# A change to a kernel

A Trainium2 kernel in raw Bass. Each change is traced through the code before it is run; then its result is given, and at the end why.

## The reference

~~~python
import numpy as np
import jax
import jax.numpy as jnp
def _softmax(x, axis=-1):
    return jax.nn.softmax(x, axis=axis)
def _gelu(x):
    return jax.nn.gelu(x, approximate=True)
def _silu(x):
    return jax.nn.silu(x)
def _sigmoid(x):
    return jax.nn.sigmoid(x)
def _layernorm(x, axis=-1, eps=1e-05):
    m = jnp.mean(x, axis=axis, keepdims=True)
    v = jnp.var(x, axis=axis, keepdims=True)
    return (x - m) / jnp.sqrt(v + eps)
def _scatter_add(tgt, idx, src, axis=0):
    return tgt.at[idx].add(src)
def _segment_sum(src, seg, n):
    return jax.ops.segment_sum(src, seg, n)
kernel_name = 'mk_xattn_ffn_d1_seqx_r8_0c244f'
def setup_inputs(seed: int=0):
    np.random.seed(seed)
    _w = jnp.asarray
    def _rec_inputs():
        import jax
        import jax.numpy as jnp
        _rk = jax.random.key(seed)
        x = -0.0002928 + 1 * jax.random.normal(jax.random.fold_in(_rk, 1), (4, 256, 128), jnp.float32)
        _lenS = 256 - jax.random.randint(jax.random.fold_in(_rk, 7), (4,), 0, max(1, 256 // 4) + 1, jnp.int32)
        _lenS2 = 64 - jax.random.randint(jax.random.fold_in(_rk, 8), (4,), 0, max(1, 64 // 4) + 1, jnp.int32)
        _ctx_1024P = jax.random.normal(jax.random.fold_in(_rk, 11), (4, 16, 128), jnp.float32)
        _ctx_1024c = jax.random.dirichlet(jax.random.fold_in(_rk, 511), 0.3 * jnp.ones((16,), jnp.float32), (4, 64))
        _ctx_1024t = jnp.einsum('bsk,bkd->bsd', _ctx_1024c, _ctx_1024P)
        _ctx_1024t = _ctx_1024t * jax.lax.rsqrt(jnp.mean(jnp.square(_ctx_1024t)) + 1e-12) * 0.953939
        ctx_1024 = -1.39393e-06 + 0.999914 * (_ctx_1024t + 0.3 * jax.random.normal(jax.random.fold_in(_rk, 611), (4, 64, 128), jnp.float32))
        _validS = jnp.arange(256)[None, :] < _lenS[:, None]
        _validS2 = jnp.arange(64)[None, :] < _lenS2[:, None]
        _causal = jnp.tril(jnp.ones((256, 256), dtype=bool))
        mask_BxS2_bk0 = jnp.logical_not(jnp.broadcast_to(_validS2[:, :], (4, 64)))
        return (x, ctx_1024, mask_BxS2_bk0)
    x, ctx_1024, mask_BxS2_bk0 = _rec_inputs()
    def _L0_xattn_setup():
        import jax, jax.numpy as jnp
        import numpy as np
        B, TQ, TK, D, H = (2, 256, 256, 128, 16)
        HD = D // H
        NUM_PAD = 32
        key = jax.random.key(seed)
        ks = jax.random.split(key, 8)
        s = 0.02
        q = jax.random.normal(ks[0], (B, TQ, D), dtype=jnp.float32)
        kv = jax.random.normal(ks[1], (B, TK, D), dtype=jnp.float32)
        key_padding_mask = jnp.broadcast_to(jnp.arange(TK) >= TK - NUM_PAD, (B, TK))
        Wq = jax.random.normal(ks[2], (D, D), dtype=jnp.float32) * s
        bq = jax.random.normal(ks[3], (D,), dtype=jnp.float32) * s
        Wkv = jax.random.normal(ks[4], (D, 2 * D), dtype=jnp.float32) * s
        bkv = jax.random.normal(ks[5], (2 * D,), dtype=jnp.float32) * s
        Wo = jax.random.normal(ks[6], (D, D), dtype=jnp.float32) * s
        bo = jax.random.normal(ks[7], (D,), dtype=jnp.float32) * s
        return {'q': q, 'kv': kv, 'key_padding_mask': key_padding_mask, 'Wq': Wq, 'bq': bq, 'Wkv': Wkv, 'bkv': bkv, 'Wo': Wo, 'bo': bo}
    _L0_xattn_all = _L0_xattn_setup()
    _L0_xattn_in = {k: v for k, v in _L0_xattn_all.items() if k in ('Wq', 'bq', 'Wkv', 'bkv', 'Wo', 'bo')}
    del _L0_xattn_all
    def _L0_ffn_setup():
        import jax, jax.numpy as jnp
        import numpy as np
        B, S, F, E, K = (4, 128, 128, 8, 2)
        H = 4 * F
        key = jax.random.key(seed)
        ks = jax.random.split(key, 7)
        def xavier(k, shape):
            fan_in, fan_out = (shape[-2], shape[-1])
            scale = jnp.sqrt(6.0 / (fan_in + fan_out))
            return jax.random.uniform(k, shape, jnp.float32, -scale, scale)
        return {'x': jax.random.normal(ks[0], (B, S, F), jnp.float32), 'Wg': xavier(ks[1], (F, E)), 'bg': jnp.zeros((E,), jnp.float32), 'W1': xavier(ks[2], (E, F, H)), 'b1': jnp.zeros((E, H), jnp.float32), 'W2': xavier(ks[3], (E, H, F)), 'b2': jnp.zeros((E, F), jnp.float32)}
    _L0_ffn_all = _L0_ffn_setup()
    _L0_ffn_in = {k: v for k, v in _L0_ffn_all.items() if k in ('Wg', 'bg', 'W1', 'b1', 'W2', 'b2')}
    del _L0_ffn_all
    return {'x': x, 'ctx_1024': ctx_1024, 'mask_BxS2_bk0': mask_BxS2_bk0, 'L0_xattn_Wq': _L0_xattn_in['Wq'], 'L0_xattn_bq': _L0_xattn_in['bq'], 'L0_xattn_Wkv': _L0_xattn_in['Wkv'], 'L0_xattn_bkv': _L0_xattn_in['bkv'], 'L0_xattn_Wo': _L0_xattn_in['Wo'], 'L0_xattn_bo': _L0_xattn_in['bo'], 'L0_ffn_Wg': _L0_ffn_in['Wg'], 'L0_ffn_bg': _L0_ffn_in['bg'], 'L0_ffn_W1': _L0_ffn_in['W1'], 'L0_ffn_b1': _L0_ffn_in['b1'], 'L0_ffn_W2': _L0_ffn_in['W2'], 'L0_ffn_b2': _L0_ffn_in['b2']}
def reference(x, ctx_1024, mask_BxS2_bk0, L0_xattn_Wq, L0_xattn_bq, L0_xattn_Wkv, L0_xattn_bkv, L0_xattn_Wo, L0_xattn_bo, L0_ffn_Wg, L0_ffn_bg, L0_ffn_W1, L0_ffn_b1, L0_ffn_W2, L0_ffn_b2):
    import jax
    import jax.numpy as jnp
    def _L0_xattn_ref(q, kv, key_padding_mask, Wq, bq, Wkv, bkv, Wo, bo):
        import jax, jax.numpy as jnp
        import numpy as np
        B, TQ, TK, D, H = (2, 256, 256, 128, 16)
        HD = D // H
        NUM_PAD = 32
        Bc, Tq, Dm = q.shape
        Tk = kv.shape[1]
        scale = HD ** (-0.5)
        Q = (q @ Wq + bq).reshape(Bc, Tq, H, HD).transpose(0, 2, 1, 3)
        KV = (kv @ Wkv + bkv).reshape(Bc, Tk, 2, H, HD).transpose(2, 0, 3, 1, 4)
        K, V = (KV[0], KV[1])
        attn = jnp.einsum('bhqd,bhkd->bhqk', Q, K) * scale
        attn = jnp.where(key_padding_mask[:, None, None, :], -jnp.inf, attn)
        attn = jax.nn.softmax(attn, axis=-1)
        out = jnp.einsum('bhqk,bhkd->bhqd', attn, V)
        out = out.transpose(0, 2, 1, 3).reshape(Bc, Tq, Dm)
        return out @ Wo + bo
    def _L0_ffn_ref(x, Wg, bg, W1, b1, W2, b2):
        import jax, jax.numpy as jnp
        import numpy as np
        B, S, F, E, K = (4, 128, 128, 8, 2)
        H = 4 * F
        gate_probs = jax.nn.softmax(x @ Wg + bg, axis=-1)
        k = K
        _, top_idx = jax.lax.top_k(gate_probs, k)
        expert_mask = jax.nn.one_hot(top_idx, gate_probs.shape[-1], dtype=gate_probs.dtype).sum(-2)
        selected = gate_probs * expert_mask
        selected = selected / (selected.sum(-1, keepdims=True) + 1e-08)
        h = jax.nn.gelu(jnp.einsum('bsf,efh->bseh', x, W1) + b1)
        expert_out = jnp.einsum('bseh,ehf->bsef', h, W2) + b2[None, None]
        return jnp.einsum('bsef,bse->bsf', expert_out, selected)
    x = x + _L0_xattn_ref(_layernorm(x, axis=-1), ctx_1024, mask_BxS2_bk0, L0_xattn_Wq, L0_xattn_bq, L0_xattn_Wkv, L0_xattn_bkv, L0_xattn_Wo, L0_xattn_bo)
    x = x + _L0_ffn_ref(_layernorm(x, axis=-1), L0_ffn_Wg, L0_ffn_bg, L0_ffn_W1, L0_ffn_b1, L0_ffn_W2, L0_ffn_b2)
    return x
_drawn_inputs = setup_inputs
def setup_inputs(seed=0):
    import zlib
    import numpy as np
    out = dict(_drawn_inputs(seed))
    spreads = {'L0_ffn_bg': (0.0, 0.1), 'L0_ffn_b1': (0.0, 0.1), 'L0_ffn_b2': (0.0, 0.1)}
    factors = {'L0_xattn_Wq': 29.052, 'L0_xattn_bq': 200.0, 'L0_xattn_bkv': 5.775}
    for name, (base, spread) in spreads.items():
        noise = np.random.default_rng([zlib.crc32(name.encode()), seed]).standard_normal(out[name].shape)
        drawn = base * np.exp(spread * noise) if base else spread * noise
        out[name] = jnp.asarray(drawn.astype(out[name].dtype))
    for name, factor in factors.items():
        out[name] = (out[name] * factor).astype(out[name].dtype)
    return out
~~~

## The kernel

This version passes the check below. Parts that the changes do not touch are left out, as marked.

~~~python
from contextlib import ExitStack
import concourse.bass as bass
from concourse import mybir
F32 = mybir.dt.float32
F32R = mybir.dt.float32r
U8 = mybir.dt.uint8
I32 = mybir.dt.int32
U32 = mybir.dt.uint32
ALU = mybir.AluOpType
ACT = mybir.ActivationFunctionType
AX = mybir.AxisListType
P = 128
# ... lines 13 to 15 left out
def build(nc, x, ctx_in, mask, Wq, bq, Wkv, bkv, Wo, bo, Wg, bg, W1, b1, W2, b2, out):
    B, S, D = x.shape
    SK = ctx_in.shape[1]
    E, _, HID = W1.shape
    T = B * S // P
    TB = S // P
    NH = 2
    TH = T // NH
    HT = TH * P
    BH = B // NH
    HC = HID // P
    HD = D // HEADS
    SCALE = float(HD) ** -0.5
    G = 4
# ... lines 30 to 32 left out
    EXT = 96
# ... lines 34 to 36 left out
    with ExitStack() as stack:
        def sb(name, shape, dt=F32):
            return stack.enter_context(nc.sbuf_tensor(name, shape, dt))
        def sem(name):
            return stack.enter_context(nc.semaphore(name))
        bank = [stack.enter_context(nc.psum_tensor(f"bank{i}", [P, 512], F32)) for i in range(8)]
# ... lines 43 to 47 left out
        wg_sb = sb("wg_sb", [P, E])
# ... lines 49 to 51 left out
        R2, RQ, RK, NR = NB1, NB1 + E, NB1 + E + G, NB1 + E + 2 * G
        bias_rows = sb("bias_rows", [NR, P])
        warm = sb("warm", [P, 1])
        bias_cols = sb("bias_cols", [P, NR])
# ... lines 56 to 60 left out
        ident = sb("ident", [P, P])
# ... lines 62 to 88 left out
        x1 = sb("x1", [P, T, D])
        mv2 = sb("mv2", [P, T, 2])
        rstd2 = sb("rstd2", [P, T])
        x2n = xn
        x2T = xnT[:].rearrange("p h q -> p (h q)")
        x2T_hi = sb("x2T_hi", [P, T * P], F32R)
        x2T_lo = sb("x2T_lo", [P, T * P], F32R)
        logit = sb("logit", [P, T, E])
# ... lines 97 to 106 left out
        selT = sb("selT", [2 * E, NH, HT], F32R)
        w_hi = sb("w_hi", [P, 2, 2, HID], F32R)
        w_lo = sb("w_lo", [P, 2, 2, HID], F32R)
        RING = 4
        hid = probs_mem[:, 0:RING * HT].rearrange("p (r q) -> p r q", r=RING)
        part = probs_mem[:, RING * HT:(RING + 2) * HT].rearrange("p (r q) -> p r q", r=2)
# ... lines 113 to 115 left out
        sel_now = sb("sel_now", [P, NH, HT])
        acc = sb("acc", [P, NH, HT])
        b1_now = sb("b1_now", [P, 2, HC])
        pick_now = sb("pick_now", [2 * E, 2, P], F32R)
        y_out = x_sb
# ... lines 121 to 129 left out
        pick_ready = sem("pick_ready")
# ... lines 131 to 137 left out
        ones_ready = sem("ones_ready")
        own_ready = sem("own_ready")
        biasT_done, bias_ready = sem("biasT_done"), sem("bias_ready")
        ctxT_done, ctxT_ready = sem("ctxT_done"), sem("ctxT_ready")
        k_done, k_hi, k_lo = (sem(n) for n in ("k_done", "k_hi", "k_lo"))
# ... lines 143 to 150 left out
        pv_done, sums_ready, attn_ready = sem("pv_done"), sem("sums_ready"), sem("attn_ready")
        proj_done, x1_ready = sem("proj_done"), sem("x1_ready")
        var2, rstd2_ready, x2n_ready = sem("var2"), sem("rstd2_ready"), sem("x2n_ready")
        x2T_done, x2T_ready, x2hi_ready, x2lo_ready = (sem(n) for n in ("x2T_done", "x2T_ready", "x2hi_ready", "x2lo_ready"))
        gate_done, logit_ready, prob_exp, sel_ready = (sem(n) for n in ("gate_done", "logit_ready", "prob_exp", "sel_ready"))
        selT_done, selT_ready = sem("selT_done"), sem("selT_ready")
        acc_zero = sem("acc_zero")
        wsplit_hi = sem("wsplit_hi")
        wsplit = sem("wsplit")
        up_done, gelu_done = sem("up_done"), sem("gelu_done")
        staged = sem("staged")
        hid_split, lo_dve, lo_pool, down_done = (sem(n) for n in ("hid_split", "lo_dve", "lo_pool", "down_done"))
        bc_done, sel_copied = sem("bc_done"), sem("sel_copied")
        y_scaled, y_added = sem("y_scaled"), sem("y_added")
        outT_done, out_ready = sem("outT_done"), sem("out_ready")
        x_t = x.rearrange("b (t p) d -> p (b t) d", p=P)
        out_t = out.rearrange("b (t p) d -> p (b t) d", p=P)
# ... lines 168 to 181 stand in the diff
            if not known(value) or value > 0:
                eng.wait_ge(s, value)
        def wait_lo(eng, unit, hc):
            if hc == HC - 1:
                after(eng, lo_pool, unit + 1)
            else:
                after(eng, lo_dve, (HC - 1) * unit + hc + 1) if not known(unit) or unit >= 0 else None
# ... lines 189 to 191 left out
        def weight(e, which):
            w = (w1_sb, w2_sb)[which]
            return w[:, e, :] if known(e) else w[:, bass.ds(e, 1), :].rearrange("p a n -> p (a n)")
# ... lines 195 to 200 left out
        def _(sp):
# ... lines 202 to 222 left out
        def _(pool):
            steps = [0]
            def link(ins):
                steps[0] += 1
                ins.then_inc(pool_step, 1)
                pool.wait_ge(pool_step, steps[0])
# ... lines 229 to 281 left out
            def weight_lo(e, slot, which):
                pool.wait_ge(wsplit_hi, 2 * e + which + 1)
                pool.tensor_tensor(w_lo[:, slot, which, :], weight(e, which), w_hi[:, slot, which, :].bitcast(F32),
                                   ALU.subtract).then_inc(wsplit, 1)
            pool.memset(acc[:], 0.0).then_inc(acc_zero, 1)
            for b in range(B):
                if b < 2:
                    pool.wait_ge(ld_w[b], 32)
                    for which in range(2):
                        pool.tensor_scalar(w_hi[:, b, which, :], weight(b, which), 1.0, 1.0, ALU.mult, ALU.mult).then_inc(wsplit_hi, 1)
                        weight_lo(b, b, which)
                pool.wait_ge(var2, b + 1)
                rstd(mv2, rstd2, TB * b, TB * (b + 1)).then_inc(rstd2_ready, 1)
            for e in range(2, E):
                pool.wait_ge(ld_w[e], 32)
            pool.wait_ge(acc_zero, 1)
# ... lines 298 to 321 stand in the diff
            act.wait_ge(half_ready, 1)
            act.activation(warm[:], minus_half[:, 0:1], ACT.Exp)
            for r, b_in in ((RK, bkv[0:D]), (RQ, bq)):
                act.dma_start(bias_rows[r:r + G, :].rearrange("g (a c) -> g a c", a=4),
                              b_in.rearrange("(g c) -> g c", g=G).unsqueeze(1).to_broadcast([G, 4, 32])).then_inc(ld_bias, 16)
            act.dma_start(bias_rows[0:NB1, :], b1.rearrange("e (c p) -> (e c) p", p=P)).then_inc(ld_bias, 16)
            act.dma_start(bias_rows[R2:R2 + E, :], b2).then_inc(ld_bias, 16)
            act.wait_ge(ctxT_done, 1)
# ... lines 330 to 342 stand in the diff
            def q_hi_of(h, g):
                act.wait_ge(q_done, G * h + g + 1)
                act.activation(q_st[0:EXT + 1, g, h * HT:(h + 1) * HT], bank[Q_BANKS[h][g]][0:EXT + 1, :], ACT.Identity,
                               bias=bias_cols[0:EXT + 1, RQ + g:RQ + g + 1]).then_inc(q_hi, 1)
            def nm_rows(b):
                act.wait_ge(nmT_done, b + 1)
                for g in range(G):
                    act.copy(q_st[EXT:P, g, b * S:(b + 1) * S], bank[7][32 * g:32 * g + 32, 0:S]).then_inc(nmT_ready, 1)
            def exps(b):
                for n in range(PR // 2):
# ... lines 353 to 355 left out
                    act.activation(probsT[:, b % 2, 2 * n:2 * n + 2, :], bank[2 + n % 2][:].rearrange("p (a q) -> p a q", a=2),
                                   ACT.Exp, scale=SCALE).then_inc(exp_done, 1)
            def sums_of(b):
                act.wait_ge(pv_done, b + 1)
                if b:
                    act.wait_ge(attn_ready, 2 * b)
                for gg in range(2):
# ... lines 363 to 378 stand in the diff
            q_hi_of(0, 2)
            q_hi_of(0, 3)
            xnT_of(1)
            q_hi_of(1, 0)
# ... lines 383 to 386 left out
            def gate_exp(h):
                t = slice(h * TH, (h + 1) * TH)
                act.wait_ge(logit_ready, h + 1)
                act.activation(prob[:, t, :], logit[:, t, :], ACT.Exp).then_inc(prob_exp, 1)
            for b in range(B):
                exps(b)
                if b >= 2:
                    x2T_of(b - 2)
                if b + 1 < B:
                    nm_rows(b + 1)
                if b == B - 1:
# ... lines 398 to 419 stand in the diff
                               bias=bias).then_inc(gelu_done, 1)
# ... lines 421 to 434 stand in the diff
        def _(dve):
            steps = [0]
            def link(ins):
                steps[0] += 1
                ins.then_inc(dve_step, 1)
                dve.wait_ge(dve_step, steps[0])
            def count(ins):
                steps[0] += 1
                ins.then_inc(dve_step, 1)
            def norm_stats(src, mv, lo, hi):
                for t in range(lo, hi):
                    ins = dve.bn_stats(stats[:, t, :], src[:, t, :])
                    count(ins)
                dve.wait_ge(dve_step, steps[0])
                for t in range(lo, hi):
                    ins = dve.bn_aggr(mv[:, t, :], stats[:, t, :])
# ... lines 451 to 466 left out
            dve.tensor_copy(wk_rep[:], wkv_sb[:, 0:D].rearrange("p (g c) -> p g c", g=G).unsqueeze(2)
                            .to_broadcast([P, G, 3, 32])).then_inc(rep_ready, 1)
            first_norm(0)
            dve.wait_ge(ld_wq, 16)
            dve.memset(wq_rep[:, :, EXT:EXT + 1], 0.0).then_inc(rep_ready, 1)
            dve.tensor_copy(wq_rep[:, :, 0:EXT].rearrange("p g (a c) -> p g a c", a=3), wq_sb[:].rearrange("p (g c) -> p g c", g=G).unsqueeze(2)
                            .to_broadcast([P, G, 3, 32])).then_inc(rep_ready, 1)
            first_stats(1)
# ... lines 475 to 482 stand in the diff
                                         op1=ALU.subtract).then_inc(k_lo, 1)
            for g in range(2):
                if g == 0:
                    dve.wait_ge(k_lo, G)
# ... lines 487 to 499 stand in the diff
                    dve.scalar_tensor_tensor(out=rows, in0=bank[Q_BANKS[h][g]][64:EXT, :],
                                             scalar=bias_cols[64:EXT, RQ + g:RQ + g + 1],
                                             in1=rows.bitcast(F32), op0=ALU.add,
                                             op1=ALU.subtract).then_inc(q_lo, 1)
# ... lines 504 to 523 left out
            def residual(b):
# ... lines 525 to 529 left out
                dve.wait_ge(x1_ready, b + 1)
                norm_stats(x1, mv2, TB * b, TB * (b + 1)).then_inc(var2, 1)
            def second_norm(b):
                dve.wait_ge(rstd2_ready, b + 1)
                for t in range(TB * b, TB * (b + 1)):
                    normalise(x2n, x1, mv2, rstd2, t).then_inc(x2n_ready, 1)
            def x2_lo(b):
                dve.wait_ge(x2hi_ready, b + 1)
                dve.wait_ge(x2T_ready, b + 1)
                c = slice(b * S, (b + 1) * S)
                dve.tensor_tensor(x2T_lo[:, c], x2T[:, c], x2T_hi[:, c].bitcast(F32), ALU.subtract).then_inc(x2lo_ready, 1)
            def logits(h):
# ... lines 542 to 553 stand in the diff
                link(dve.tensor_reduce(psumv[:, t], prob[:, t, :], AX.X, ALU.add))
                link(dve.reciprocal(psumv[:, t], psumv[:, t]))
                link(dve.tensor_tensor(prob[:, t, :], prob[:, t, :], bc(psumv[:, t].unsqueeze(2)), ALU.mult))
                for u in range(h * TH, (h + 1) * TH):
                    count(dve.max(top[:, u, :], prob[:, u, :]))
# ... lines 559 to 564 stand in the diff
                count(dve.tensor_tensor(second[:, t, :], col_e[:].unsqueeze(1).to_broadcast([P, TH, E]),
                                        bc(top_at[:, t, 1:2]), ALU.is_equal))
                link(dve.tensor_tensor(norm[:, t], top[:, t, 0], top[:, t, 1], ALU.add))
                count(dve.tensor_tensor(first[:, t, :], first[:, t, :], second[:, t, :], ALU.add))
                link(dve.tensor_scalar(norm[:, t], norm[:, t], 1e-8, None, ALU.add))
                count(dve.reciprocal(norm[:, t], norm[:, t]))
                link(dve.tensor_tensor(sel[:, t, :], prob[:, t, :], first[:, t, :], ALU.mult))
                link(dve.tensor_tensor(sel[:, t, :], sel[:, t, :], bc(norm[:, t].unsqueeze(2)), ALU.mult))
# ... lines 573 to 579 stand in the diff
                maxima(0, t)
# ... lines 581 to 587 stand in the diff
            for j in range(2):
                rows = slice(SK * j, SK * (j + 1))
                cols = slice(HD * j, HD * (j + 1))
                for b in range(B):
                    dve.tensor_tensor(v_diag[rows, b, :, cols],
# ... lines 593 to 604 stand in the diff
                    maxima(b + 1, 1)
                    max_parts(b + 1)
                if b >= 1:
                    normed_values(b - 1)
                if b >= 2:
# ... lines 610 to 635 stand in the diff
                    j = i * PER + jj
                    dve.wait_ge(gelu_done, j + 1)
                    dve.tensor_copy(hid_hi[:, jj % RING, :], hid[:, jj % RING, :]).then_inc(hid_split, 1)
# ... lines 639 to 652 stand in the diff
                            scale(i, uu)
# ... lines 654 to 687 stand in the diff
                ins.then_inc(xnT_done, 1)
            def queries(h, groups):
                pe.wait_ge(xnT_ready, h + 1)
# ... lines 691 to 697 stand in the diff
                t, half = TB * b + n // 2, n % 2
                at = 2 * TB * b + n
                if at >= 2:
                    pe.wait_ge(max_read, at - 1)
                for gg in range(2):
                    g = 2 * half + gg
                    ins = pe.matmul(bank[half][:, gg * 256:(gg + 1) * 256], q_st[0:EXT + 1, g, t * P:(t + 1) * P],
                                    k_blk[0:EXT + 1, g, b, :, :].rearrange("p j k -> p (j k)"), start=True, stop=True)
                ins.then_inc(s_done, 1)
            def max_rows(b):
# ... lines 708 to 712 left out
                for t in range(TB):
                    ins = pe.transpose(bank[7][:, t * P:(t + 1) * P],
                                       nm_cols[:, TB * b + t, :, :].rearrange("p g r -> p (g r)").bitcast(F32), ident[:])
                ins.then_inc(nmT_done, 1)
            def scoresT(b, n):
# ... lines 718 to 722 left out
                for k in range(2):
                    pair = 2 * n + k
                    g, j = pair // 2, 2 * (pair % 2)
                    ins = pe.matmul(bank[2 + n % 2][:, k * S:(k + 1) * S], k_blk[:, g, b, j:j + 2, :].rearrange("p j k -> p (j k)"),
                                    q_st[:, g, b * S:(b + 1) * S], start=True, stop=True)
                ins.then_inc(st_done, 1)
            def values(b, gg):
                if gg == 0:
                    if b >= 2:
                        pe.wait_ge(attn_ready, 2 * (b - 1))
                    else:
                        pe.wait_ge(q_lo, G + 3)
                        pe.wait_ge(v_ready, 2 * B)
                for pair in range(PR // 2 * gg, PR // 2 * (gg + 1)):
                    pe.wait_ge(exp_done, PR // 2 * b + pair // 2 + 1)
                    ins = pe.matmul(bank[4 + b % 2][:, gg * S:(gg + 1) * S], v_blk[:, b, pair * P:(pair + 1) * P],
                                    probsT[:, b % 2, pair, :], start=(pair % 4 == 0), stop=(pair % 4 == 3))
                if gg:
                    ins.then_inc(pv_done, 1)
            def project(b):
# ... lines 743 to 748 stand in the diff
                ins.then_inc(proj_done, 1)
            def turn_x2(b):
# ... lines 751 to 772 stand in the diff
            ins.then_inc(v_done, 1)
            pe.wait_ge(q_lo, G)
            pe.wait_ge(k_blk_dve, 2 * GH)
# ... lines 776 to 786 left out
            for b in range(B):
                pe.wait_ge(nmT_ready, G * (b + 1))
                if b + 1 == BH:
                    pe.wait_ge(q_lo, 2 * G)
# ... lines 791 to 794 left out
                if b >= 2:
                    turn_x2(b - 2)
                values(b, 0)
                if b + 1 < B:
# ... lines 799 to 815 stand in the diff
                w = slice(hc * P, (hc + 1) * P)
                q = slice(c * HT, (c + 1) * HT)
                for n, (a, m) in enumerate(((w_hi, x2T_hi), (w_hi, x2T_lo), (w_lo, x2T_hi))):
                    ins = pe.matmul(bank[jj % RING][:], a[:, slot, 0, w], m[:, q], start=(n == 0), stop=(n == 2))
# ... lines 820 to 874 stand in the diff
def kernel(**inputs):
    import numpy as np
    import concourse.bacc as bacc
# ... lines 878 to 888 left out
~~~

## The check

Each version is built for the chip and then run in the instruction-level simulator with its race detector on. The run must end, and the outputs must be finite and agree with the reference within bounds. A version can fail by a data race, a semaphore race, a deadlock, NaN or inf, wrong values, a read of memory that it has not written, or a refusal by the build. The simulator fills memory that was never written with NaN and refuses most reads of bytes that still belong to an earlier tile.

## Change 1, to the kernel above

~~~diff
--- before.py
+++ after.py
@@ -168,14 +168,19 @@
         block = stack.enter_context(nc.Block())
         PER = 2 * NH * HC
         ITER = E // 2
+        def unit_of(uu):
+            return uu % 2, uu // 2
         AHEAD = RING
+        SPLITS = {0: (1, 0), 3 * HC: (0, 0), HC - 1: (1, 1), 4 * HC - 1: (0, 1)}
         known = lambda v: isinstance(v, int)
         def k_bank(g, lo, hi):
             return bank[(2, 3, 4, 6)[g]][lo:hi, 0:KEYS]
+        def x2_bank(b):
+            return 6 if b < BH else 7
+        K_ORDER = (2, 3, 0, 1)
         Q_BANKS = ((0, 1, 4, 6), (2, 3, 4, 6))
         v_diag = v_blk[:].rearrange("p b (r w) -> p b r w", r=PR)
         V_FILLS = 5
-        WARM_UP = 8
         PV = (slice(0, HALF), slice(HALF, P))
         PS = (slice(HALF, P), slice(0, HALF))
         def after(eng, s, value):
@@ -298,24 +303,23 @@
             def body(i):
                 for jj in range(PER):
                     j = i * PER + jj
-                    slot = jj // (2 * HC)
                     if jj % HC == HC - 1:
                         pool.wait_ge(hid_split, j + 1)
                         hid_low(pool, jj).then_inc(lo_pool, 1)
-                    e = 2 * i + slot + 1
-                    if jj % (2 * HC) in (4, 6) and not (known(i) and not 2 <= e < E):
-                        weight_lo(e, 1 - slot, jj % (2 * HC) // 2 - 2)
+                    if jj in SPLITS:
+                        slot, which = SPLITS[jj]
+                        e = 2 * i + 2 - slot
+                        if not (known(i) and not 2 <= e < E):
+                            weight_lo(e, slot, which)
                     if jj % HC == 1:
                         unit = 2 * NH * i + jj // HC - 2
                         if not known(unit) or unit >= 0:
-                            add(unit, jj // HC % 2)
-            def add(unit, c):
+                            add(unit, unit_of((jj // HC - 2) % (2 * NH))[1], jj // HC % 2)
+            def add(unit, c, r):
                 pool.wait_ge(y_scaled, unit + 1)
-                after(pool, y_added, unit - 1)
-                pool.tensor_tensor(acc[:, c, :], acc[:, c, :], part[:, c, :], ALU.add).then_inc(y_added, 1)
+                after(pool, y_added, unit)
+                pool.tensor_tensor(acc[:, c, :], acc[:, c, :], part[:, r, :], ALU.add).then_inc(y_added, 1)
             iterations(pool, body)
-            for c in range(NH):
-                add(NH * (E - 1) + c, c)
         @block.scalar
         def _(act):
             act.dma_start(ctx_sb[:], ctx_in.rearrange("b k d -> (b k) d").rearrange("(t p) d -> p t d", p=P)).then_inc(ld_ctx, 16)
@@ -330,13 +334,13 @@
             for c in range(2):
                 act.copy(ctxT[:, :, c, :], bank[6][:, 0:KEYS].rearrange("p (b k) -> p b k", b=B)).then_inc(ctxT_ready, 1)
             act.wait_ge(biasT_done, 1)
-            act.copy(bias_cols[:], bank[7][:, 0:NR]).then_inc(bias_ready, 1)
+            act.copy(bias_cols[:], bank[5][:, 0:NR]).then_inc(bias_ready, 1)
             act.wait_ge(bias_ready, 1)
-            for g in range(G):
-                act.wait_ge(k_done, g + 1)
+            def keys_hi(n):
+                g = K_ORDER[n]
+                act.wait_ge(k_done, n + 1)
                 act.activation(k_mix[:, g, :], k_bank(g, 0, EXT), ACT.Identity,
                                bias=bias_cols[0:EXT, RK + g:RK + g + 1]).then_inc(k_hi, 1)
-            act.wait_ge(ones_ready, 1)
             def xnT_of(h):
                 act.wait_ge(xnT_done, h + 1)
                 act.copy(xnT[:, h, :], bank[7][:]).then_inc(xnT_ready, 1)
@@ -363,16 +367,21 @@
                     act.copy(sumT[PV[gg], :], bank[4 + b % 2][PS[gg], gg * S:(gg + 1) * S]).then_inc(sums_ready, 1)
             def x2T_of(b):
                 act.wait_ge(x2T_done, b + 1)
-                act.copy(x2T_hi[:, b * S:(b + 1) * S], bank[6][:, 0:S]).then_inc(x2hi_ready, 1)
-                act.copy(x2T[:, b * S:(b + 1) * S], bank[6][:, 0:S]).then_inc(x2T_ready, 1)
+                act.copy(x2T_hi[:, b * S:(b + 1) * S], bank[x2_bank(b)][:, 0:S]).then_inc(x2hi_ready, 1)
+                act.copy(x2T[:, b * S:(b + 1) * S], bank[x2_bank(b)][:, 0:S]).then_inc(x2T_ready, 1)
             def k_blocks(g):
                 act.wait_ge(own_ready, 1)
-                act.wait_ge(k_lo, g - 1)
+                act.wait_ge(k_lo, K_ORDER.index(g) + 1)
                 for j in range(GH):
                     act.activation(k_blk[0:EXT, g, :, j, :], k_mix[:, g, :].rearrange("p (b k) -> p b k", b=B).bitcast(F32),
                                    ACT.Copy, scale=own_head[0:EXT, j:j + 1]).then_inc(k_blk_act, 1)
+            keys_hi(0)
+            keys_hi(1)
             xnT_of(0)
+            keys_hi(2)
+            keys_hi(3)
             k_blocks(2)
+            act.wait_ge(ones_ready, 1)
             q_hi_of(0, 0)
             q_hi_of(0, 1)
             k_blocks(3)
@@ -398,22 +407,19 @@
                     gate_exp(0)
                 sums_of(b)
             x2T_of(B - 2)
-            x2T_of(B - 1)
-            gate_exp(1)
             def selT_of(h):
                 act.wait_ge(selT_done, h + 1)
-                act.copy(selT[:, h, :], bank[6 - h][0:2 * E, :]).then_inc(selT_ready, 1)
-            selT_of(0)
+                act.copy(selT[:, h, :], bank[6 + h][0:2 * E, :]).then_inc(selT_ready, 1)
             def weights_of_tokens(i, uu):
                 unit = 2 * NH * i + uu
                 act.wait_ge(bc_done, unit + 1)
                 after(act, y_scaled, unit - 1)
-                act.copy(sel_now[:, uu % NH, :], bank[6 + uu % NH][:]).then_inc(sel_copied, 1)
+                act.copy(sel_now[:, uu % 2, :], bank[6][:]).then_inc(sel_copied, 1)
             def gelu(i, jj):
                 j = i * PER + jj
-                slot = jj // (2 * HC)
-                if jj % (2 * HC) == 0:
-                    act.wait_ge(staged, 2 * (2 * i + slot + 1))
+                slot = unit_of(jj // HC)[0]
+                if jj % HC == 0:
+                    act.wait_ge(staged, 2 * (2 * i + slot) + 1)
                 act.wait_ge(up_done, j + 1)
                 bias = b1_now[:, slot, jj % HC:jj % HC + 1]
                 act.activation(hid[:, jj % RING, :], bank[jj % RING][:], ACT.Gelu_apprx_tanh,
@@ -421,14 +427,20 @@
             def body(i):
                 for jj in range(PER):
                     gelu(i, jj)
-                    if jj % HC == 1:
+                    if jj % HC == 2:
                         uu = jj // HC - 1
                         if uu >= 0:
                             weights_of_tokens(i, uu)
                         elif not known(i) or i > 0:
                             weights_of_tokens(i - 1, 2 * NH + uu)
-                    if known(i) and i == 0 and jj == HC - 1:
-                        selT_of(1)
+                    if known(i) and i == 0:
+                        if jj == 3:
+                            selT_of(0)
+                            x2T_of(B - 1)
+                        if jj == 5:
+                            gate_exp(1)
+                        if jj == 10:
+                            selT_of(1)
             iterations(act, body)
             weights_of_tokens(ITER - 1, 2 * NH - 1)
         @block.vector
@@ -475,8 +487,8 @@
             dve.wait_ge(bias_ready, 1)
             dve.memset(bias_cols[EXT:EXT + 1, RQ:RQ + G], 1.0).then_inc(ones_ready, 1)
             dve.wait_ge(own_ready, 1)
-            for g in (2, 3, 0, 1):
-                dve.wait_ge(k_hi, g + 1)
+            for n, g in enumerate(K_ORDER):
+                dve.wait_ge(k_hi, n + 1)
                 dve.scalar_tensor_tensor(out=k_mix[32:64, g, :], in0=k_bank(g, 32, 64),
                                          scalar=bias_cols[32:64, RK + g:RK + g + 1],
                                          in1=k_mix[32:64, g, :].bitcast(F32), op0=ALU.add,
@@ -487,13 +499,14 @@
                 for j in range(GH):
                     dve.tensor_scalar(k_blk[0:EXT, g, :, j, :], k_mix[:, g, :].rearrange("p (b k) -> p b k", b=B).bitcast(F32),
                                       own_head[0:EXT, j:j + 1], None, ALU.mult).then_inc(k_blk_dve, 1)
-            def stage(e, slot):
+            def stage_b1(e, slot):
                 cols = bias_cols[:, e * HC:(e + 1) * HC] if known(e) else bias_cols[:, bass.ds(e * HC, HC)]
                 dve.tensor_copy(b1_now[:, slot, :], cols).then_inc(staged, 1)
+            def stage_pick(e, slot):
                 col = pick[:, e:e + 1] if known(e) else pick[:, bass.ds(e, 1)]
                 dve.tensor_copy(pick_now[:, slot, :], col.to_broadcast([2 * E, P])).then_inc(staged, 1)
-            def q_lo_of(h):
-                for g in range(G):
+            def q_lo_of(h, groups):
+                for g in groups:
                     n = G * h + g
                     dve.wait_ge(q_hi, n + 1)
                     rows = q_st[64:EXT, g, h * HT:(h + 1) * HT]
@@ -542,12 +555,12 @@
                 t = slice(h * TH, (h + 1) * TH)
                 dve.wait_ge(gate_done, BH * (h + 1))
                 dve.wait_ge(ld_bg, 16)
-                link(dve.tensor_tensor(logit[:, t, :], bank[6][:, S + h * TH * E:S + (h + 1) * TH * E].rearrange("p (t e) -> p t e", t=TH),
+                link(dve.tensor_tensor(logit[:, t, :], bank[x2_bank(BH * h)][:, S + h * TH * E:S + (h + 1) * TH * E].rearrange("p (t e) -> p t e", t=TH),
                                        bg_bc[:].unsqueeze(1).to_broadcast([P, TH, E]), ALU.add))
                 link(dve.tensor_reduce(lmax[:, t], logit[:, t, :], AX.X, ALU.max))
                 dve.tensor_tensor(logit[:, t, :], logit[:, t, :], lmax[:, t].unsqueeze(2).to_broadcast([P, TH, E]),
                                   ALU.subtract).then_inc(logit_ready, 1)
-            def select(h):
+            def two_largest(h):
                 t = slice(h * TH, (h + 1) * TH)
                 bc = lambda a: a.to_broadcast([P, TH, E])
                 dve.wait_ge(prob_exp, h + 1)
@@ -559,6 +572,9 @@
                 dve.wait_ge(dve_step, steps[0])
                 for u in range(h * TH, (h + 1) * TH):
                     count(dve.max_index(top_at[:, u, :], top[:, u, :], prob[:, u, :]))
+            def select(h):
+                t = slice(h * TH, (h + 1) * TH)
+                bc = lambda a: a.to_broadcast([P, TH, E])
                 dve.wait_ge(dve_step, steps[0])
                 count(dve.tensor_tensor(first[:, t, :], col_e[:].unsqueeze(1).to_broadcast([P, TH, E]),
                                         bc(top_at[:, t, 0:1]), ALU.is_equal))
@@ -573,7 +589,7 @@
                 link(dve.tensor_copy(sel_parts[:, t, 0:E], sel[:, t, :]))
                 dve.tensor_tensor(sel_parts[:, t, E:2 * E], sel[:, t, :], sel_parts[:, t, 0:E].bitcast(F32),
                                   ALU.subtract).then_inc(sel_ready, 1)
-            q_lo_of(0)
+            q_lo_of(0, range(G))
             first_norm(1)
             dve.wait_ge(fill_ready, 1)
             for t in range(TB):
@@ -581,7 +597,7 @@
             max_parts(0)
             dve.wait_ge(ident_ready, 1)
             dve.tensor_tensor(pick[:], ident[0:2 * E, 0:E], ident[0:2 * E, E:2 * E], ALU.add).then_inc(pick_ready, 1)
-            q_lo_of(1)
+            q_lo_of(1, (0, 1, 2))
             dve.wait_ge(v_done, 1)
             dve.wait_ge(ld_bv, 16)
             dve.wait_ge(v_filled, V_FILLS)
@@ -593,12 +609,15 @@
                                       bank[5][rows, b * D:(b + 1) * D].rearrange("p (r w) -> p r w", r=PR)[:, :, cols],
                                       bv_bc[rows, :].rearrange("p (r w) -> p r w", r=PR)[:, :, cols],
                                       ALU.add).then_inc(v_ready, 1)
-            dve.wait_ge(pick_ready, 1)
-            for e in range(2):
-                stage(e, e)
             for b in range(B):
                 if b + 1 < B:
                     maxima(b + 1, 0)
+                if b == 0:
+                    q_lo_of(1, (3,))
+                    dve.wait_ge(pick_ready, 1)
+                    for e in range(2):
+                        stage_b1(e, e)
+                        stage_pick(e, e)
                 if b >= 2:
                     second_norm(b - 2)
                 if b + 1 < B:
@@ -610,26 +629,34 @@
                     x2_lo(b - 2)
                 if b == B - 1:
                     logits(0)
-                    select(0)
                 if b >= 1:
                     residual(b - 1)
+            two_largest(0)
             second_norm(B - 2)
             normed_values(B - 1)
+            select(0)
             residual(B - 1)
             x2_lo(B - 2)
-            second_norm(B - 1)
-            x2_lo(B - 1)
-            logits(1)
-            select(1)
+            def second_half(jj):
+                if jj == 0:
+                    second_norm(B - 1)
+                if jj == 1:
+                    x2_lo(B - 1)
+                if jj == 2:
+                    logits(1)
+                if jj == 5:
+                    two_largest(1)
+                if jj == 6:
+                    select(1)
             def scale(i, uu):
                 unit = 2 * NH * i + uu
-                e = 2 * i + uu // NH
-                c = uu % NH
+                e = 2 * i + unit_of(uu)[0]
+                r = uu % 2
                 dve.wait_ge(down_done, HC * (unit + 1))
                 dve.wait_ge(sel_copied, unit + 1)
                 after(dve, y_added, unit - 1)
                 bias = bias_cols[:, R2 + e:R2 + e + 1] if known(i) else bias_cols[:, bass.ds(R2 + e, 1)]
-                dve.scalar_tensor_tensor(out=part[:, c, :], in0=bank[4 + c][:], scalar=bias, in1=sel_now[:, c, :],
+                dve.scalar_tensor_tensor(out=part[:, r, :], in0=bank[4 + r][:], scalar=bias, in1=sel_now[:, r, :],
                                          op0=ALU.add, op1=ALU.mult).then_inc(y_scaled, 1)
             def body(i):
                 for jj in range(PER):
@@ -639,14 +666,20 @@
                     if jj % HC < HC - 1:
                         dve.wait_ge(hid_split, j + 1)
                         hid_low(dve, jj).then_inc(lo_dve, 1)
-                    e = 2 * i + jj // (2 * HC) + 1
-                    if jj % (2 * HC) in (4, 6) and not (known(i) and not 2 <= e < E):
-                        which = jj % (2 * HC) // 2 - 2
-                        dve.wait_ge(down_done, 2 * HC * (e - 1))
-                        dve.tensor_copy(w_hi[:, 1 - jj // (2 * HC), which, :], weight(e, which)).then_inc(wsplit_hi, 1)
-                        if which == 0:
-                            dve.wait_ge(gelu_done, 2 * HC * (e - 1))
-                            stage(e, 1 - jj // (2 * HC))
+                    if jj in SPLITS:
+                        slot, which = SPLITS[jj]
+                        e = 2 * i + 2 - slot
+                        if not (known(i) and not 2 <= e < E):
+                            last = PER * i + (0 if slot else 3 * HC)
+                            dve.wait_ge((up_done, down_done)[which], last)
+                            dve.tensor_copy(w_hi[:, slot, which, :], weight(e, which)).then_inc(wsplit_hi, 1)
+                            if which == 0:
+                                dve.wait_ge(gelu_done, last)
+                                stage_b1(e, slot)
+                            else:
+                                stage_pick(e, slot)
+                    if known(i) and i == 0:
+                        second_half(jj)
                     if jj % HC == 0:
                         uu = jj // HC - 2
                         if uu >= 0:
@@ -654,34 +687,38 @@
                         elif not known(i) or i > 0:
                             scale(i - 1, 2 * NH + uu)
             iterations(dve, body)
-            for c in range(NH):
-                scale(ITER - 1, NH + c)
+            scale(ITER - 1, 2 * NH - 2)
+            scale(ITER - 1, 2 * NH - 1)
             for h in range(NH):
                 dve.wait_ge(outT_done, h + 1)
                 t = slice(h * TH, (h + 1) * TH)
-                dve.tensor_tensor(y_out[:, t, :], bank[6 + h][:].rearrange("p (t d) -> p t d", t=TH), x1[:, t, :],
+                dve.tensor_tensor(y_out[:, t, :], bank[h][:].rearrange("p (t d) -> p t d", t=TH), x1[:, t, :],
                                   ALU.add).then_inc(out_ready, 1)
         @block.tensor
         def _(pe):
             pe.wait_ge(ident_ready, 1)
-            for _ in range(WARM_UP):
-                pe.transpose(bank[0][:, 0:P], ident[:], ident[:])
+            def warm_up(n):
+                for _ in range(n):
+                    pe.transpose(bank[0][:, 0:P], ident[:], ident[:])
+            warm_up(8)
             pe.wait_ge(ld_ctx, 16)
             for c in range(KEYS // P):
                 ins = pe.transpose(bank[6][:, c * P:(c + 1) * P], ctx_sb[:, c, :], ident[:])
             ins.then_inc(ctxT_done, 1)
+            warm_up(6)
             pe.wait_ge(ctxT_ready, 2)
             pe.wait_ge(rep_ready, 1)
-            for g in range(G):
+            def keys(n):
+                g = K_ORDER[n]
                 pe.matmul(k_bank(g, 0, EXT), wk_rep[:, g, :, :].rearrange("p a c -> p (a c)"), ctxT[:, :, 0, :],
                           start=True, stop=True).then_inc(k_done, 1)
+            keys(0)
+            keys(1)
             pe.wait_ge(ld_bias, 16 * 4)
-            pe.transpose(bank[7][:, 0:NR], bias_rows[:], ident[0:NR, 0:NR]).then_inc(biasT_done, 1)
+            pe.transpose(bank[5][:, 0:NR], bias_rows[:], ident[0:NR, 0:NR]).then_inc(biasT_done, 1)
             def turn_x(h):
                 pe.wait_ge(xn_ready, TH * (h + 1))
-                if h == 0:
-                    pe.wait_ge(bias_ready, 1)
-                else:
+                if h:
                     pe.wait_ge(xnT_ready, 1)
                 for t in range(TH):
                     ins = pe.transpose(bank[7][:, t * P:(t + 1) * P], xn[:, h * TH + t, :], ident[:])
@@ -691,7 +728,7 @@
                 pe.wait_ge(rep_ready, 3)
                 for g in groups:
                     if h == 0 and g >= 2:
-                        pe.wait_ge(k_lo, g - 1)
+                        pe.wait_ge(k_lo, G)
                     pe.matmul(bank[Q_BANKS[h][g]][0:EXT + 1, :], wq_rep[:, g, :], xnT[:, h, :],
                               start=True, stop=True).then_inc(q_done, 1)
             def scores(b, n):
@@ -743,6 +780,8 @@
                 pe.wait_ge(attn_ready, 2 * (b + 1))
                 pe.wait_ge(ld_wo, 16)
                 pe.wait_ge(nmT_ready, G * min(b + 3, B))
+                if b == B - 1:
+                    pe.wait_ge(x2T_ready, b)
                 for t in range(TB):
                     ins = pe.matmul(bank[7][:, t * D:(t + 1) * D], attnT[:, b % 2, t * P:(t + 1) * P], wo_sb[:],
                                     start=True, stop=True)
@@ -751,22 +790,24 @@
                 pe.wait_ge(x2n_ready, TB * (b + 1))
                 if b:
                     pe.wait_ge(x2T_ready, b)
-                    if b == BH:
-                        pe.wait_ge(logit_ready, 1)
+                    pe.wait_ge(x1_ready, b + 1)
                 else:
                     pe.wait_ge(q_lo, 2 * G)
                 for t in range(TB):
-                    ins = pe.transpose(bank[6][:, t * P:(t + 1) * P], x2n[:, TB * b + t, :], ident[:])
+                    ins = pe.transpose(bank[x2_bank(b)][:, t * P:(t + 1) * P], x2n[:, TB * b + t, :], ident[:])
                 ins.then_inc(x2T_done, 1)
             def gates(b):
                 pe.wait_ge(x2T_ready, b + 1)
                 pe.wait_ge(ld_wg, 16)
                 for t in range(TB * b, TB * (b + 1)):
                     at = S + t * E
-                    ins = pe.matmul(bank[6][:, at:at + E], x2T[:, t * P:(t + 1) * P], wg_sb[:], start=True, stop=True)
+                    ins = pe.matmul(bank[x2_bank(b)][:, at:at + E], x2T[:, t * P:(t + 1) * P], wg_sb[:], start=True, stop=True)
                 ins.then_inc(gate_done, 1)
             turn_x(0)
+            keys(2)
+            keys(3)
             queries(0, range(G))
+            pe.wait_ge(bias_ready, 1)
             for b in range(B):
                 ins = pe.matmul(bank[5][:, b * D:(b + 1) * D], ctxT[:, b, :, :].rearrange("p a k -> p (a k)"),
                                 wkv_sb[:, D:2 * D], start=True, stop=True)
@@ -799,17 +840,18 @@
                     max_rows(b + 1)
                 if b >= 2:
                     gates(b - 2)
+                if b == B - 1:
+                    project(b - 1)
                 values(b, 1)
-                if b >= 1:
+                if 1 <= b < B - 1:
                     project(b - 1)
             def up(i, jj):
                 j = i * PER + jj
-                slot = jj // (2 * HC)
-                c = jj // HC % NH
+                slot, c = unit_of(jj // HC)
                 hc = jj % HC
-                if jj % (2 * HC) == 0:
+                if hc == 0:
                     pe.wait_ge(wsplit, 2 * (2 * i + slot) + 1)
-                if known(i) and i == 0 and jj in (0, HC):
+                if known(i) and i == 0 and jj in (0, 2 * HC):
                     pe.wait_ge(x2hi_ready, BH * (c + 1))
                     pe.wait_ge(x2lo_ready, BH * (c + 1))
                 after(pe, gelu_done, j - RING + 1)
@@ -820,55 +862,70 @@
                 ins.then_inc(up_done, 1)
             def down(i, jj):
                 j = i * PER + jj
-                slot = jj // (2 * HC)
-                c = jj // HC % NH
+                slot, c = unit_of(jj // HC)
+                unit = 2 * NH * i + jj // HC
                 hc = jj % HC
-                if jj % (2 * HC) == 0:
+                if hc == 0:
                     pe.wait_ge(wsplit, 2 * (2 * i + slot) + 2)
-                if hc == 0:
-                    after(pe, y_scaled, 2 * NH * i + jj // HC - 1)
-                    if known(i) and i == 0 and slot == 0:
+                    after(pe, y_scaled, unit - 1)
+                    if known(i) and i == 0 and jj == HC:
+                        pe.wait_ge(attn_ready, 2 * B)
+                if hc == 1:
+                    if known(i) and i == 0:
                         pe.wait_ge(selT_ready, c + 1)
+                    after(pe, sel_copied, unit)
                     pe.wait_ge(staged, 2 * (2 * i + slot + 1))
-                    pe.matmul(bank[6 + c][:], pick_now[:, slot, :], selT[:, c, :], start=True, stop=True).then_inc(bc_done, 1)
+                    pe.matmul(bank[6][:], pick_now[:, slot, :], selT[:, c, :], start=True, stop=True).then_inc(bc_done, 1)
                 wait_lo(pe, i * 2 * NH + jj // HC, hc)
                 w = slice(hc * D, (hc + 1) * D)
                 for n, (a, m) in enumerate(((w_hi, hid_hi), (w_hi, hid_lo), (w_lo, hid_hi))):
-                    ins = pe.matmul(bank[4 + c][:], a[:, slot, 1, w], m[:, jj % RING, :],
+                    ins = pe.matmul(bank[4 + jj // HC % 2][:], a[:, slot, 1, w], m[:, jj % RING, :],
                                     start=(hc == 0 and n == 0), stop=(hc == HC - 1 and n == 2))
                 ins.then_inc(down_done, 1)
             def turn_sel(h):
                 pe.wait_ge(sel_ready, h + 1)
+                pe.wait_ge(logit_ready, h + 1)
                 for t in range(TH):
-                    ins = pe.transpose(bank[6 - h][0:2 * E, t * P:(t + 1) * P],
+                    ins = pe.transpose(bank[6 + h][0:2 * E, t * P:(t + 1) * P],
                                        sel_parts[:, h * TH + t, :].bitcast(F32), ident[:])
                 ins.then_inc(selT_done, 1)
             pe.wait_ge(exp_done, PR // 2 * B)
+            up(0, 0)
             turn_x2(B - 2)
-            up(0, 0)
+            up(0, 1)
             gates(B - 2)
-            up(0, 1)
+            up(0, 2)
             project(B - 1)
-            up(0, 2)
             up(0, 3)
-            turn_x2(B - 1)
-            gates(B - 1)
-            pe.wait_ge(logit_ready, NH)
             turn_sel(0)
-            turn_sel(1)
             def body(i):
                 for jj in range(PER):
+                    if known(i) and i == 0:
+                        if jj == 1:
+                            turn_x2(B - 1)
+                        if jj == 2:
+                            gates(B - 1)
+                        if jj == 7:
+                            turn_sel(1)
                     down(i, jj)
                     if jj + AHEAD < PER:
                         up(i, jj + AHEAD)
                     elif not known(i) or i < ITER - 1:
                         up(i + 1, jj + AHEAD - PER)
             iterations(pe, body)
-            for h in range(NH):
-                pe.wait_ge(y_added, NH * (E - 1) + h + 1)
+            def turn_back(h, src, start, stop):
                 for t in range(TH):
-                    ins = pe.transpose(bank[6 + h][:, t * P:(t + 1) * P], acc[:, h, t * P:(t + 1) * P], ident[:])
-                ins.then_inc(outT_done, 1)
+                    ins = pe.matmul(bank[h][:, t * P:(t + 1) * P], src[:, t * P:(t + 1) * P], ident[:],
+                                    start=(start and t == 0), stop=(stop and t == TH - 1))
+                return ins
+            pe.wait_ge(gelu_done, E * NH * HC)
+            pe.wait_ge(y_added, NH * E - 2)
+            turn_back(0, acc[:, 0, :], True, True).then_inc(outT_done, 1)
+            turn_back(1, acc[:, 1, :], True, False)
+            pe.wait_ge(y_scaled, NH * E - 1)
+            turn_back(1, part[:, 0, :], False, False)
+            pe.wait_ge(y_scaled, NH * E)
+            turn_back(1, part[:, 1, :], False, True).then_inc(outT_done, 1)
     return nc
 INS = ["x", "ctx_1024", "mask_BxS2_bk0", "L0_xattn_Wq", "L0_xattn_bq", "L0_xattn_Wkv", "L0_xattn_bkv",
        "L0_xattn_Wo", "L0_xattn_bo", "L0_ffn_Wg", "L0_ffn_bg", "L0_ffn_W1", "L0_ffn_b1", "L0_ffn_W2", "L0_ffn_b2"]
~~~

### Trace

1. Hunks in order.
- Head: `unit_of` makes units (slot0,c0),(slot1,c0),(slot0,c1),(slot1,c1); `SPLITS`, `x2_bank`, `K_ORDER`.
- Pool: weight splits at `jj` 0, 3, 12, 15; `add` takes ring index `r`; the last two adds go.
- ACT: `bias_cols` from bank 5; `keys_hi` in `K_ORDER`; `x2T_of` from bank 6 or 7; `selT_of` from `6+h`; one bank 6 for token weights; second-half work inside the body.
- DVE: `stage` split; `q_lo_of` takes groups; `select` split; `second_half`; new split waits; output from banks 0 and 1.
- PE: key order, `warm_up`, `project`, `turn_x2`, `gates`, `up`, `down`, `turn_sel`, and `turn_back` by matmul.

2. Keys. PE writes banks 4, 6, 2, 3 for g = 2, 3, 0, 1; `k_done`, `k_hi` and `k_lo` all count in that order. Bank 6 held ctxT, closed by `pe.wait_ge(ctxT_ready, 2)`. `queries(0)` for banks 4 and 6 waits `k_lo` 4. That needs ACT `keys_hi(2)`, `keys_hi(3)`, which follow `xnT_of(0)`; PE issues `turn_x(0)`, `keys(2)`, `keys(3)` before the queries. No cycle. `k_blocks` waits index+1: 1 for g=2, 2 for g=3, correct. The moved `ones_ready` wait still precedes `q_hi_of`, the first use of bias row 96.

3. Bank 5 holds the bias transpose. The value matmuls overwrite it after `pe.wait_ge(bias_ready, 1)`. Bank 7 is then free for `turn_x(0)`, so the removed wait there is not needed.

4. Can delaying `q_lo_of(1, (3,))` past `maxima(1, 0)` block PE? `values(0, 0)` waits `q_lo` G+3 = 7, exactly the count of the first seven. The 2G wait in the loop sits at `b + 1 == BH`, b = 1. Scores of batch 1 use h = 0. Bank 6 is reused by `turn_x2(0)` after `q_lo` 2G. Lines 718 to 722 and 791 to 794 are left out, so the wait in `scoresT` is unseen; nothing printed makes a cycle.

5. Bank 7 is now shared by `project` and `turn_x2(2)`, `turn_x2(3)`. `turn_x2(2)` waits `x1_ready` 3, so residual(2) has read. `project(3)` waits `x2T_ready` 3, so ACT has copied. `turn_x2(3)` waits `x1_ready` 4. Does `project(3)` destroy gates(2)? It writes columns 0 to 255; gates(2) are at 256+32 and up. The PSUM page of the Trainium skill says `first_mm` clears bits, not data, so the logits survive. `project(2)`, moved before `values(3, 1)`, follows `turn_x2(1)`, which waits `x1_ready` 2; its `attn_ready` 6 comes from normed_values(2), earlier on DVE.

6. Bank 6: logits(0) reads it, `turn_sel(0)` waits `logit_ready` 1, and the first bc matmul waits `selT_ready` 1. Later ones wait `sel_copied >= unit`. Bank 7: `turn_sel(1)` waits `logit_ready` 2. Closed.

7. Prologue of the FFN. `up(0,0)` to `up(0,3)` need no gelu count. `up(0,0)` waits `exp_done` 16 (banks 2, 3) and `x2lo_ready` 2. DVE runs two_largest(0), second_norm(2), normed_values(3), select(0), residual(3), x2_lo(2); PE runs turn_x2(2), gates(2), project(3), turn_sel(0). Each wait looks backwards: `attn_ready` 8 from normed_values(3), `x2n_ready` 6 from second_norm(2), `sel_ready` 1 from select(0). Bank 4 for unit 0 is free because `project(3)` already waited `attn_ready` 8.

8. Body, i = 0, by hand.
- jj=0: DVE makes hid_hi and hid_lo, then second_norm(3). PE does down(0), up(4).
- jj=1: PE turn_x2(3) needs `x2n_ready` 8, given. down(1) needs `selT_ready` 1; ACT gives it after gelu 3, whose up 3 is issued. ACT then copies x2T(3); DVE x2_lo(3) waits for that after its own hid_low(1), so down(1) is served.
- jj=2: PE gates(3) precede down(2); DVE logits(1) follows.
- jj=5: ACT gate_exp(1) after gelu 5, whose up follows down(1); DVE two_largest(1) waits `prob_exp` 2. jj=6: select(1).
- jj=7: turn_sel(1) waits `sel_ready` 2. down(9) needs `selT_ready` 2, made after gelu 10; up(10) follows down(6).
- up(8), after down(4), waits `x2lo_ready` 4, made at DVE jj=1.
No cycle.

9. Steady state for unit u. ACT copies unit u-1 after gelu 4u+2. down(4u+1) waits `sel_copied` u; up(4u+2) was issued after down(4u-2). down(4u) waits `y_scaled` u-1; DVE scales unit u-2 at j=4u, needing only up(4u), issued after down(4u-4). scale waits `y_added` u-1, so `part[r]` of u-2 has been consumed; `sel_now` is guarded by `y_scaled` u-1.

10. Weight slots. e = 2i+2 in slot 0: jj=12 waits `up_done` 16i+12, past up 8..11, the last use; jj=15 waits `down_done` 16i+12. e = 2i+1 in slot 1: jj=0 and jj=3 wait 16i. i=0 skips e=1; i=3 skips e=8 and splits 7. `wsplit` reaches 2e+1, 2e+2 in order: 2, 3, 4 and so on. up(i+1,0), after down(i,12), needs the jj=12 split, whose waits are met by up 11. `staged` runs b1, pick for each e: gelu needs 2e+1, bc needs 2e+2. `gelu_done` guards `b1_now`, and `down_done` guards `pick_now`.

11. Do Pool's four `wsplit_hi` increments precede DVE's fifth? DVE at jj=12 has waited `gelu_done` 13, so up(12), after down(8), after down(4) with `wsplit` 4. Ordered. The same chain carries Pool's `ld_w` waits, since `lo_pool` of jj=3 comes after them.

12. Accumulator. Pool adds at jj%4==1 units 4i-2, 4i-1, 4i, 4i+1 with c = 1,1,0,0 and r = 0,1,0,1. At i=3 the last is unit 13, so `y_added` is 14 = NH*E-2. Units 14 and 15, both c=1, remain in `part[0]`, `part[1]`.

13. `turn_back`: `lhsT` is a slice of acc and the moving operand is `ident`, so the product is the transpose. `start` only at t=0 clears the whole bank's bits; t = 1..3 find clear bits and overwrite, and the `part` passes add, as the PSUM page states. acc[0] is one full group in bank 0, acc[1] plus two parts in bank 1. Banks 0 and 1 are free after `gelu_done` 64. `y_scaled` 15 covers `part[0]`, 16 covers `part[1]`. Is `part` F32 like `ident`? The allocation is left out, but Pool reads it unbitcast, unlike the F32R tensors, which are bitcast. DVE reads banks 0 and 1 after `outT_done`, incremented by the last matmul of each.

14. select split: `t` and `bc` are redefined; `first` and `second` stay in `select`, which waits all `dve_step` counts. `steps` advances inside static i=0 only.

15. Nothing printed breaks. The riskiest access is `turn_back(1, part[...])` accumulating into bank 1, closed by the `y_scaled` waits and the bit rule. Second is the delayed `q_lo` with unseen scoresT waits. The forecast is a pass.

Verdict before the run: it passes the check (chance of passing: 82 in 100).

### Result

The version passed the check.

## Why change 1 passed

A near version gave wrong values:

~~~text
output 0 (4, 256, 128): relative error 1.404e-01 (under 2e-2 is asked for); farthest at (0, 116, 48): 2.2260046005249023 for 0.6591600179672241
~~~

From that version to this one:

~~~diff
--- before.py
+++ after.py
@@ -688,6 +688,6 @@
                             scale(i - 1, 2 * NH + uu)
             iterations(dve, body)
-            for c in range(NH):
-                scale(ITER - 1, NH + c)
+            scale(ITER - 1, 2 * NH - 2)
+            scale(ITER - 1, 2 * NH - 1)
             for h in range(NH):
                 dve.wait_ge(outT_done, h + 1)
@@ -914,14 +914,17 @@
                         up(i + 1, jj + AHEAD - PER)
             iterations(pe, body)
-            for h in range(NH):
-                pe.wait_ge(y_added, NH * (E - 1) + h - 1)
-                pe.wait_ge(gelu_done, E * NH * HC)
+            def turn_back(h, src, start, stop):
                 for t in range(TH):
-                    pe.matmul(bank[h][:, t * P:(t + 1) * P], acc[:, h, t * P:(t + 1) * P], ident[:], start=(t == 0), stop=False)
-                pe.wait_ge(y_scaled, NH * (E - 1) + h + 1)
-                for t in range(TH):
-                    ins = pe.matmul(bank[h][:, t * P:(t + 1) * P], part[:, h, t * P:(t + 1) * P], ident[:], start=False,
-                                    stop=(t == TH - 1))
-                ins.then_inc(outT_done, 1)
+                    ins = pe.matmul(bank[h][:, t * P:(t + 1) * P], src[:, t * P:(t + 1) * P], ident[:],
+                                    start=(start and t == 0), stop=(stop and t == TH - 1))
+                return ins
+            pe.wait_ge(gelu_done, E * NH * HC)
+            pe.wait_ge(y_added, NH * E - 2)
+            turn_back(0, acc[:, 0, :], True, True).then_inc(outT_done, 1)
+            turn_back(1, acc[:, 1, :], True, False)
+            pe.wait_ge(y_scaled, NH * E - 1)
+            turn_back(1, part[:, 0, :], False, False)
+            pe.wait_ge(y_scaled, NH * E)
+            turn_back(1, part[:, 1, :], False, True).then_inc(outT_done, 1)
     return nc
 INS = ["x", "ctx_1024", "mask_BxS2_bk0", "L0_xattn_Wq", "L0_xattn_bq", "L0_xattn_Wkv", "L0_xattn_bkv",
~~~

The easiest place to break is the new tail. With `return uu % 2, uu // 2`, the last two units, 14 and 15 (uu = 2 and 3), are experts 6 and 7, both for token half 1. Pool's last add is unit 13, so these two are still in `part[:, 0]` and `part[:, 1]`. Both must join `acc[:, 1]`; the lines that do it are `turn_back(1, part[:, 0, :], False, False)` and `turn_back(1, part[:, 1, :], False, True)`, behind `y_scaled` 15 and 16.

The near version transposed `part[:, h, ...]` into `bank[h]`. Half 0 thus received expert 6's term for half 1, and half 1 lost it. The message fits: the farthest element, (0, 116, 48), lies in batch 0, which is half 0, and the values are finite. Its `scale(ITER - 1, NH + c)` calls already meant uu = 2 and 3, so that edit changes nothing.

The near `y_added` wait for half 0 was 13, one short of unit 13's add. It is not the fault: `down(3, 15)` on PE waits `lo_pool` 16, which Pool gives at jj=15, after that add at jj=13 in its own order.

The mapping rule comes from the code. That `start=False` matmuls add where the bits are set, while t = 1 to 3 overwrite cleared ones, is in the Trainium skill's PSUM page.

On a chip. No chip run of this version is shown, and a pass in the simulator leaves that open.

The trace in hindsight. Steps 12 and 13 decided it: units 14 and 15 both have c=1, and both parts go to bank 1. Step 9 has a false word: scaling unit u-2 is said to be "needing only up(4u)". `scale` also waits `down_done` 4(u-1), `sel_copied` u-1 and `y_added` u-3; these are earlier work (the copy follows gelu 4u-2), so no cycle arises and the conclusion stands.

The result settles, in the simulator, the doubt in steps 4 and 15 over the unprinted `scoresT` waits. For step 13's inference that `part` is F32 like `ident`, it shows that the build takes these matmuls and the values agree; the allocation behind `part` is left out. Step 14 rests on `iterations`, also left out, giving a static i = 0.

To carry over. When a change reorders which unit carries which token half, recompute the half of the last units left unadded and check that each leftover ring slot is summed into that half, rather than the half with the slot's index.
